# A change to a kernel

A Trainium2 kernel in raw Bass. Each change is traced through the code before it is run; then its result is given, and at the end why.

## The inputs

From the reference program:

~~~python
kernel_name = 'mk_decoder_postln_d1_seqx_r4_cc5b64'
~~~

The reference program's inputs, by name, type and shape:

~~~text
x: float32 [2, 1024, 256]
ctx_1024: float32 [2, 64, 256]
itok_BxSx64_0_2047: int32 [2, 1024, 64]
L0_attn_Wq: float32 [256, 128]
L0_attn_Wk: float32 [256, 128]
L0_attn_Wv: float32 [256, 256]
L0_attn_Wgk1: float32 [256, 16]
L0_attn_Wgk2: float32 [16, 128]
L0_attn_bgk2: float32 [128]
L0_attn_Wg: float32 [256, 256]
L0_attn_gnw: float32 [16]
L0_attn_Wo: float32 [256, 256]
L0_xattn_W_q: float32 [256, 256]
L0_xattn_W_kv_down: float32 [128, 256]
L0_xattn_W_kv_up: float32 [512, 128]
L0_xattn_W_out: float32 [256, 256]
L0_ffn_ln1_g: float32 [256]
L0_ffn_ln1_b: float32 [256]
L0_ffn_ln2_g: float32 [256]
L0_ffn_ln2_b: float32 [256]
L0_ffn_Wq: float32 [256, 256]
L0_ffn_bq: float32 [256]
L0_ffn_Wk: float32 [256, 256]
L0_ffn_bk: float32 [256]
L0_ffn_Wv: float32 [256, 256]
L0_ffn_bv: float32 [256]
L0_ffn_Wo: float32 [256, 256]
L0_ffn_bo: float32 [256]
L0_ffn_Wr: float32 [256, 8]
L0_ffn_br: float32 [8]
L0_ffn_e_w1: float32 [8, 256, 1024]
L0_ffn_e_b1: float32 [8, 1024]
L0_ffn_e_w2: float32 [8, 1024, 256]
L0_ffn_e_b2: float32 [8, 256]
~~~

## The kernel

This version passes the check below. Parts that the changes do not touch are left out, as marked.

~~~python
from contextlib import ExitStack
import concourse.bass as bass
from concourse import mybir
F32 = mybir.dt.float32
F32R = mybir.dt.float32r
BF16 = mybir.dt.bfloat16
I32 = mybir.dt.int32
ALU = mybir.AluOpType
ACT = mybir.ActivationFunctionType
AX = mybir.AxisListType
P = 128
B = 2
T = 1024
N = B * T
D = 256
KD = D // P
H = 16
HD = D // H
DK = 8
LOW = 16
NT = N // P
BLK = 512
NB = N // BLK
TB = BLK // P
NCTX = 64
# ... lines 26 to 31 left out
MASKED = -1e30
HG = P // HD
class Steps:
    def __init__(self, sem, names, before=()):
        self.sem, self.names, self.before = sem, list(names), ["start", *before]
        assert len(set(self.names)) == len(self.names)
    def at(self, name, i=0):
        if name in self.before:
            return self.before.index(name) + 1
        return len(self.before) + i * len(self.names) + self.names.index(name) + 1
    def rounds(self, i):
        return len(self.before) + i * len(self.names)
class Kernel:
# ... lines 45 to 48 left out
    def sb(self, ctx, name, shape, dt=F32):
        return ctx.enter_context(self.nc.sbuf_tensor(name, shape, dt))
    def sem(self, name):
        return self.top.enter_context(self.nc.semaphore(name))
    def steps(self, name, names, before=()):
        return Steps(self.sem(name), names, before)
# ... lines 55 to 57 left out
            self.PS = self.top.enter_context(nc.psum_tensor("PS", [P, 8, BLK], F32))
# ... lines 59 to 62 left out
            self.apart = self.sem("apart")
# ... lines 64 to 118 left out
        sb = lambda n, s, dt=F32: self.sb(c, n, s, dt)
# ... lines 120 to 125 left out
    def gla_setup(self, c):
        nc, a, PS, X, ident, G, R, Wvp = self.nc, self.a, self.PS, self.X, self.ident, self.G, self.headsum, self.Wvp
        sb = lambda n, s, dt=F32: self.sb(c, n, s, dt)
# ... lines 129 to 135 left out
        loads = [(self.Wq, "L0_attn_Wq"), (self.Wk, "L0_attn_Wk"), (self.Wgk1, "L0_attn_Wgk1"), (Wv, "L0_attn_Wv"),
                 (self.Wo, "L0_attn_Wo")]
        n_w = 16 * (len(loads) + 3)
        C = self.steps("g_c", ["zero", "zeror", "eps", "ident", "r1", "r2"])
        S = self.steps("g_pe", [n for k in range(NB) for n in (f"t{k}", f"g{k}")])
        V = self.steps("g_dve", [f"x0{k}" for k in range(NB)] + ["wv0", "wv1"] + [f"gn{k}" for k in range(NB)])
        A = self.steps("g_act", [n for k in range(NB) for n in (f"x1{k}", f"silu{k}")])
# ... lines 143 to 208 left out
        nc, PS, XT = self.nc, self.PS, self.XT
        sb = lambda n, s, dt=F32: self.sb(c, n, s, dt)
        lowT, z, az = sb("lowT", [LOW, BLK]), sb("z", [P, N]), sb("az", [P, N])
        S = self.steps("gg_pe", ["low", "q", "k", "z"])
        A = self.steps("gg_act", ["low", "z", "abs", "q", "exp"])
# ... lines 214 to 234 left out
                    e.wait_ge(A.sem, A.at("low", i))
# ... lines 236 to 241 left out
                    e.wait_ge(S.sem, S.at("low", i))
# ... lines 243 to 278 left out
    def gla_scan(self, c):
        nc, PS, XTp, Wvp = self.nc, self.PS, self.XTp, self.Wvp
        sb = lambda n, s, dt=F32: self.sb(c, n, s, dt)
        self.O = O = sb("O", [P, NT, D])
        with ExitStack() as c2:
            sb2 = lambda n, s, dt=F32: self.sb(c2, n, s, dt)
            kv, hs = sb2("kv", [P, 2, T]), sb2("hs", [P, 2, T])
            R, RW = 5, 3
# ... lines 287 to 293 left out
            C = self.steps("gs_pool", [f"qh{j}" for j in range(HD) if on_pool(j)])
# ... lines 295 to 334 left out
                        def turn(t):
                            e.wait_ge(A.sem, A.at("o3", i))
                            if t >= 2:
                                e.wait_ge(A.sem, A.at(f"tok{t - 2}", i))
                            for g in range(4):
                                last = e.transpose(PS[:, 6 + t % 2, g * P:(g + 1) * P], OT[:, g, t * P:(t + 1) * P], self.ident[:, :])
                            last.then_inc(S.sem, 1)
# ... lines 342 to 409 left out
    def gla_out(self, c):
        idxT, cid, win, L = self.idxT, self.cid, self.win, self.L
        nc, PS, X, O, G = self.nc, self.PS, self.X, self.O, self.G
        sb = lambda n, s, dt=F32: self.sb(c, n, s, dt)
# ... lines 414 to 417 left out
        A = self.steps("go_act", ["ogT1", "sd"])
# ... lines 419 to 421 left out
        R = 8
        assert NB * 4 * 4 == NCTX
        hot, cntT = sb("c_hot", [P, R, T], BF16), sb("c_cntT", [P, T])
        lc, none = sb("c_lc", [P, T // P, P]), sb("c_none", [P, T // P, P])
        CS = self.steps("cc_pe", [f"c{r}" for r in range(R)], before=["zero"])
        CS2 = self.steps("cc_pe2", ["turn"])
        CV = self.steps("cc_dve", [f"hot{r}" for r in range(R)])
# ... lines 429 to 479 left out
                    e.wait_ge(S.sem, S.at("turn", i))
# ... lines 481 to 485 left out
                e.wait_ge(CV2.sem, CV2.at("none"))
# ... lines 487 to 509 left out
                    e.wait_ge(S.sem, S.at("turn", i))
# ... lines 511 to 528 left out
                e.wait_ge(CS2.sem, CS2.at("turn"))
# ... lines 530 to 533 left out
                e.wait_ge(CV2.sem, CV2.at("none"))
# ... lines 535 to 539 left out
        sb = lambda n, s, dt=F32: self.sb(c, n, s, dt)
# ... lines 541 to 543 left out
        self.half = sb("c_half", [P, 2, HD])
# ... lines 545 to 555 left out
        self.C = self.steps("cs_pool", ["z1", "z2", "z3", "z4", "z5", "cid", "m16a", "half_a", "w1", "sa1", "m16b", "half_b", "w2", "sa2"])
# ... lines 557 to 561 left out
    def cross_constants(self, e):
        a, C, s_w, m16, half, win, selaug, cid = self.a, self.C, self.s_cw, self.m16, self.half, self.win, self.selaug, self.cid
# ... lines 564 to 574 left out
        sel = lambda t, op, fill, base, pattern, cm: e.affine_select(out=t, in_=t, compare_op=op, fill=fill, base=base,
                                                                     pattern=pattern, channel_multiplier=cm)
# ... lines 577 to 589 left out
    def cross_setup(self):
        nc, PS = self.nc, self.PS
        WqT, WoutT, Kblk, Vblk, half = self.WqT, self.WoutT, self.Kblk, self.Vblk, self.half
        wq, wout, up, down, ctx = self.wq, self.wout, self.up, self.down, self.ctx
        m16, idx, idxT, s_i, s_w, C = self.m16, self.idx, self.idxT, self.s_i, self.s_cw, self.C
# ... lines 595 to 670 left out
    def cross_blocks(self, c):
        nc, PS, X, L, ident = self.nc, self.PS, self.X, self.L, self.ident
        sb = lambda n, s, dt=F32: self.sb(c, n, s, dt)
# ... lines 674 to 677 left out
        Wq, K = parts("c_Wqp", [P, KD, D]), parts("c_Kp", [P, B, KD, HG, NCTX])
        Lr, identr = sb("c_Lr", [P, B, T // P, NCTX], F32R), sb("c_idr", [P, P], F32R)
# ... lines 680 to 685 left out
        VC = self.steps("cb_const", ["Whi", "Khi", "Wlo", "Klo", "L", "ident"])
# ... lines 687 to 694 left out
        def blocks(e, body):
# ... lines 696 to 698 left out
        with nc.Block() as block:
# ... lines 700 to 703 left out
            def _(e):
                e.sem_inc(S1.sem, 1)
                e.sem_inc(S2.sem, 1)
                def turn(m):
                    e.wait_ge(A1.sem, A1.at("xs", m))
                    self.transposes(e, xs, 0, (0, 1)).then_inc(S1.sem, 1)
# ... lines 710 to 720 left out
                def scores(m, b, i, t):
                    e.wait_ge(V1.sem, V1.at(f"m{t - 2}" if t >= 2 else "qlo1", m))
                    e.wait_ge(A1.sem, A1.at("q1", m))
                    for g in range(KD):
                        bank = PS[:, 2 * (t % 2) + g, :]
                        for n, (u, v) in enumerate(PASSES):
                            e.matmul(bank, qT[b][u][:, g, t * P:(t + 1) * P], K[v][:, b, g, :, :].rearrange("p h c -> p (h c)"),
                                     start=n == 0, stop=False)
                        last = e.matmul(bank, identr[:, :], Lr[:, b, i * TB + t, :].unsqueeze(1).broadcast_to((P, HG, NCTX)),
                                        start=False, stop=True)
                    last.then_inc(S1.sem, 1)
# ... lines 732 to 736 left out
                def exps(m, b, ks):
                    for k in ks:
# ... lines 739 to 744 left out
                        g, bank = k // 4, PS[:, 4 + k % 2, :]
# ... lines 746 to 755 left out
                        e.wait_ge(V2.sem, V2.at("o0", m))
# ... lines 757 to 764 left out
                    e.wait_ge(V2.sem, V2.at("o1", m))
# ... lines 766 to 790 left out
            def _(e):
# ... lines 792 to 796 left out
                    e.wait_ge(S1.sem, S1.at("turn", m))
                    e.activation(xT[0][:, 1, :], PS[:, 1, :], ACT.Copy).then_inc(A1.sem, 1)
                def q1(m, b):
# ... lines 800 to 822 left out
            def _(e):
# ... lines 824 to 835 left out
                    e.wait_ge(S1.sem, S1.at("turn", m))
# ... lines 837 to 845 left out
                    e.wait_ge(V1.sem, V1.at("q0", m))
                    for g in range(KD):
                        if g:
                            e.wait_ge(A1.sem, A1.at("q1", m))
# ... lines 850 to 852 left out
                def maximum(m, t):
                    e.wait_ge(S1.sem, S1.at(f"s{t}", m))
                    e.tensor_reduce(aug[:, t, NCTX:NCTX + H], s_banks(t).rearrange("p b (h c) -> p (b h) c", c=NCTX),
                                            AX.X, ALU.max, negate=True).then_inc(V1.sem, 1)
# ... lines 857 to 898 left out
    def self_attention(self, experts=True):
        nc = self.nc
        self.parts = nc.dram_tensor("qk_parts", (4, B * D, T), F32).ap()
# ... lines 902 to 917 left out
    def qkv(self, c):
        nc, a, PS, X, V_ = self.nc, self.a, self.PS, self.X, self.V
        sb = lambda n, s, dt=F32: self.sb(c, n, s, dt)
# ... lines 921 to 925 left out
        part = [sb(n, [P, KD, BLK], F32R) for n in ("f_qhi", "f_qlo", "f_khi", "f_klo")]
# ... lines 927 to 929 left out
        A = self.steps("f_act", ["hT1", "q", "k"])
# ... lines 931 to 934 left out
        with nc.Block() as block:
            @block.gpsimd
            def _(e):
                e.memset(V_[:, :, :, HD:2 * HD], 1.0).then_inc(s_z, 1)
# ... lines 939 to 957 left out
            def _(e):
# ... lines 959 to 964 left out
                with e.Fori(0, NB) as i:
                    e.wait_ge(S.sem, S.at("turn", i))
# ... lines 967 to 974 left out
            def _(e):
# ... lines 976 to 983 left out
                with e.Fori(0, NB) as i:
                    e.wait_ge(S.sem, S.at("turn", i))
                    e.tensor_copy(hT[:, 0, :], PS[:, 0, :]).then_inc(V.sem, 1)
                    norm(i + 1)
                    for n, (name, src) in enumerate((("q", qf), ("k", kf))):
                        hi, lo = part[2 * n], part[2 * n + 1]
                        e.wait_ge(A.sem, A.at(name, i))
                        e.wait_ge(s_st, 16 + 16 * 4 * i)
                        e.tensor_copy(hi[:, :, :], src[:, :, :]).then_inc(V.sem, 1)
                        e.wait_ge(V.sem, V.at(name + "hi", i))
                        e.tensor_tensor(lo[:, :, :], src[:, :, :], hi[:, :, :].bitcast(F32), ALU.subtract).then_inc(V.sem, 1)
                    e.wait_ge(S.sem, S.at("v", i))
                    e.wait_ge(s_z, 1)
                    e.tensor_tensor(V_[:, bass.ds(i * TB, TB), :, 0:HD], self.pair_banks(6).rearrange("p t (h d) -> p t h d", h=H),
                                           bv[:, :].rearrange("p (h d) -> p h d", h=H).unsqueeze(1).broadcast_to((P, TB, H, HD)), ALU.add).then_inc(V.sem, 1)
            @block.sync
            def _(e):
# ... lines 1001 to 1007 left out
                dst = self.parts.rearrange("q (b g p) t -> q b p g t", b=B, g=KD)
                with e.Fori(0, B) as b:
                    with e.Fori(0, T // BLK) as cc:
                        for n, name in enumerate(("qhi", "qlo", "khi", "klo")):
                            e.wait_ge(V.sem, V.at(name, b * 2 + cc))
                            e.dma_start(dst[n, b, :, :, bass.ds(cc * BLK, BLK)], part[n][:, :, :].bitcast(F32)).then_inc(s_st, 16)
                e.wait_ge(s_st, 16 + 16 * 4 * NB)
    def attend_buffers(self, c):
# ... lines 1016 to 1074 stand in the diff
        VC = self.steps("a_max", [f"c{u}" for u in range(NU)])
# ... lines 1076 to 1084 stand in the diff
            return 2 * ((p + 1 + slot) % 2)
        with nc.Block() as block:
# ... lines 1087 to 1118 stand in the diff
                    for slot, part in slots:
                        r = HALF * r2 + HD * slot
                        e.dma_start(dst[r:r + HD, :, cols].bitcast(F32), parts[part, n, r2, :, :, cols]).then_inc(sem, 16)
            def load_q(e, p, n, h):
                load_part(e, Q[p], ((0, 0), (1, 0), (3, 1)), n, h, (s_low, s_qh)[h][p])
            def load_k(e, p, n, h):
# ... lines 1125 to 1134 stand in the diff
                        e.wait_ge(SE.sem, SE.at(f"e{HIGH_KEYS}", g))
                        e.sem_inc(self.apart, 1)
                        load_k(e, p, g + 2, 1)
                        e.wait_ge(SE.sem, SE.at(f"e{HIGH}", g))
                        e.sem_inc(self.apart, 1)
                        load_q(e, p, g + 2, 1)
                        e.wait_ge(SE.sem, SE.at(f"e{NB_ - 1}", g))
                        e.sem_inc(self.apart, 1)
                        load_k(e, p, g + 2, 0)
                        load_q(e, p, g + 2, 0)
            @block.tensor
# ... lines 1146 to 1282 stand in the diff
                group(NG // 2 - 1, 0, next_two=False)
                group(NG // 2 - 1, 1, next_one=False, next_two=False)
# ... lines 1285 to 1291 stand in the diff
                e.sem_inc(AO.sem, 1)
# ... lines 1293 to 1299 stand in the diff
                def group(i, p, next_one=True):
# ... lines 1301 to 1310 stand in the diff
                            row_half(g + 1, 1 - p, 1 - ROWS_AT.index(b), p)
                with e.Fori(0, NG // 2 - 1) as i:
                    for p in range(2):
                        group(i, p)
                group(NG // 2 - 1, 0)
                group(NG // 2 - 1, 1, next_one=False)
            @block.vector
            def _(e):
                e.sem_inc(VC.sem, 1)
                e.sem_inc(VP.sem, 1)
                e.sem_inc(VR.sem, 1)
# ... lines 1322 to 1339 stand in the diff
                    e.wait_ge(VC.sem, VC.at(f"c{NU - 1}", m))
                    e.tensor_reduce(nm[:, :, :, :].rearrange("p r s q -> p (r s q)"), M[:, :, :, :, :].rearrange("p r s q k -> p (r s q) k"),
                                    AX.X, ALU.min).then_inc(VP.sem, 1)
                    e.wait_ge(VP.sem, VP.at("min", m))
                    e.tensor_copy(part_cols(0), nm[:, :, :, :]).then_inc(VP.sem, 1)
# ... lines 1345 to 1370 stand in the diff
                        group(i, p)
                group(NG // 2 - 1, 0, next_two=False)
                group(NG // 2 - 1, 1, next_one=False, next_two=False)
    def route_buffers(self, c):
        sb = lambda n, s, dt=F32: self.sb(c, n, s, dt)
        self.route_weights = (sb("r_Wo", [P, KD, D]), sb("r_bo", [P, D]), sb("r_g2", [P, D]), sb("r_b2", [P, D]),
                              sb("r_Wr", [P, KD, E]), sb("r_br", [P, E]), sb("r_eb2", [E, D]), self.sem("r_w"), 16 * 7)
    def load_route_weights(self, e):
        a, (Wo, bo, g2, b2, Wr, br, eb2, s_w, _) = self.a, self.route_weights
# ... lines 1380 to 1385 left out
        nc, a, PS, X, OT = self.nc, self.a, self.PS, self.X, self.OT
        sb = lambda n, s, dt=F32: self.sb(c, n, s, dt)
        NG4 = H // 4
        Wo, bo, g2, b2, Wr, br, eb2, s_w, n_w = self.route_weights
        os_, rec, on, onT = sb("r_os", [P, NG4, BLK]), sb("r_rec", [P, TB, H]), sb("r_on", [P, TB, D]), sb("r_onT", [P, KD, BLK])
# ... lines 1391 to 1582 left out
        sb = lambda n, s, dt=F32: self.sb(c, n, s, dt)
# ... lines 1584 to 1603 left out
    def split_next_weights(self, e, i, p, k):
# ... lines 1605 to 1607 left out
        part = slice(h * raw.shape[1] // 2, (h + 1) * raw.shape[1] // 2)
# ... lines 1609 to 1615 left out
    def experts(self, c):
        nc, a, PS, X = self.nc, self.a, self.PS, self.X
        sb = lambda n, s, dt=F32: self.sb(c, n, s, dt)
# ... lines 1619 to 1627 left out
        A = self.steps("x_act", [f"g{f}" for f in fs], ["b1"])
# ... lines 1629 to 1631 left out
        with nc.Block() as block:
            @block.sync
            def _(e):
# ... lines 1635 to 1640 left out
                dst = self.out.rearrange("b (t p) d -> p (b t) d", p=P)
# ... lines 1642 to 1758 left out
~~~

## The check

Each version is built for the chip and then run in the instruction-level simulator with its race detector on. The run must end, and the outputs must be finite and agree with the reference within bounds. A version can fail by a data race, a semaphore race, a deadlock, NaN or inf, wrong values, a read of memory that it has not written, or a refusal by the build. The simulator fills memory that was never written with NaN and refuses most reads of bytes that still belong to an earlier tile. The race detector takes semaphore waits and drains, with what follows from them, as order. Queue order serves between TensorE's matmuls and transposes, except in the row-tile case below; on another engine it does not order a compute instruction's write after an earlier compute instruction's read, whatever the distance. It also counts as data races, when nothing orders them, two engines on one PSUM bank and 32-partition quadrant, reads included; two matmuls from different row tiles of one tiling mode into one bank and quadrant; and two Pool instructions in which different Q7 cores both read or both write the same 16 partitions, the cores being counted from each operand's start partition. A wait on an engine's compute instruction covers its earlier compute instructions. Most reads of SBUF or PSUM bytes last written under another tensor's name are refused, padding included.

## Change 1, to the kernel above

~~~diff
--- before.py
+++ after.py
@@ -1016,59 +1016,65 @@
         sb = lambda n, s, dt=F32: self.sb(c, n, s, dt)
         self.Q = [sb(f"aQ{p}", [P, 2, T], F32R) for p in range(2)]
         self.K = [sb(f"aK{p}", [P, 2, T], F32R) for p in range(2)]
-        self.identr, self.maskq, self.maskk = sb("a_idr", [P, P], F32R), sb("a_mq", [P, P], F32R), sb("a_mk", [P, P], F32R)
+        self.identr, self.maskq = sb("a_idr", [P, P], F32R), sb("a_mq", [P, P], F32R)
+        self.ident2, self.maskq2 = sb("a_id2", [P, 2, P], F32R), sb("a_mq2", [P, 2, P], F32R)
     AUG = 2 * HD
     HALF = P // 2
     def attend_constants(self, e, s):
-        for t in (self.identr[:, :], self.maskq[:, :], self.maskk[:, :], self.Q[0][:, :, :], self.Q[1][:, :, :],
+        for t in (self.identr[:, :], self.maskq[:, :], self.Q[0][:, :, :], self.Q[1][:, :, :],
                   self.K[0][:, :, :], self.K[1][:, :, :]):
             e.memset(t.bitcast(F32), 0.0).then_inc(s, 1)
-        e.wait_ge(s, 7)
+        e.wait_ge(s, 6)
         sel = lambda t, op, fill, pattern, cm: e.affine_select(out=t[:, :], in_=t[:, :], compare_op=op, fill=fill, base=0,
                                                                pattern=pattern, channel_multiplier=cm).then_inc(s, 1)
         sel(self.identr, ALU.not_equal, 1.0, [[-1, P]], 1)
         sel(self.maskq, ALU.is_ge, MASKED, [[-1, P]], 1)
-        sel(self.maskk, ALU.is_ge, MASKED, [[1, P]], -1)
-        e.wait_ge(s, 10)
+        e.wait_ge(s, 8)
         for p in range(2):
             for r in (self.AUG, self.AUG + self.HALF):
                 e.memset(self.K[p][r:r + 2, 0, :].bitcast(F32), 1.0).then_inc(s, 1)
                 e.memset(self.K[p][r:r + 4, 1, :].bitcast(F32), 1.0).then_inc(s, 1)
-        e.wait_ge(s, 18)
+        e.wait_ge(s, 16)
         for p in range(2):
             for r in (self.AUG, self.AUG + self.HALF):
                 e.memset(self.K[p][r:r + 2, 1, :].bitcast(F32), 0.0).then_inc(s, 1)
-        e.wait_ge(s, 22)
+        e.wait_ge(s, 20)
     def attend(self, c):
         nc, PS, V_, OT, Q, K = self.nc, self.PS, self.V, self.OT, self.Q, self.K
         sb = lambda n, s, dt=F32: self.sb(c, n, s, dt)
         NG, NK, G4, HALF, AUG = B * H // 4, T // P, 4, self.HALF, self.AUG
-        NQ = T // BLK
-        assert NQ == 2 and TB == 4
+        assert T // BLK == 2 and TB == 4
         Vs = [sb(f"aV{p}", [P, NK, G4, 2 * HD]) for p in range(2)]
-        Pb = [sb(f"aP{r}", [P, G4, BLK]) for r in range(2)]
-        ORD = (3, 1, 2, 0)
-        M, nm = sb("a_M", [P, 2, 2, NK, 5]), sb("a_nm", [P, 2, 2, NK])
+        Pb, P2 = [sb(f"aP{r}", [P, G4, BLK]) for r in range(2)], sb("aP2", [P, 2, BLK])
+        ORD = (2, 0, 1, 3)
+        M, nm = sb("a_M", [P, 2, 2, NK, 4]), sb("a_nm", [P, 2, 2, NK])
         nmp = sb("a_nmp", [P, NK, P], F32R)
         part_cols = lambda part: nmp[:, :, :].rearrange("p q (r c) -> p r c q", r=2)[:, :, AUG + part:AUG + part + 4:2, :]
         parts = self.parts.rearrange("q (n s r2 r) t -> q n r2 r s t", s=2, r2=2, r=HD)
-        UNITS = [("diag", 1, 0), ("diag", 1, 1), ("three", 1, 0), ("three", 1, 1), ("two", 1, None)]
-        UNITS += [("full", ORD[o] + TB, s) for o in range(4) for s in range(2)]
-        UNITS += [("diag", 0, 0), ("diag", 0, 1), ("three", 0, 0), ("three", 0, 1), ("two", 0, None)]
+        high = [("q3", 1, 0), ("q3", 1, 1), ("q2", 1, 0), ("q2", 1, 1), ("q1", 1, None)]
+        full = [("full", t, s) for t in range(TB, NK) for s in range(2)]
+        low = [("q3", 0, 0), ("q3", 0, 1), ("q2", 0, 0), ("q2", 0, 1), ("q1", 0, None)]
+        UNITS = high + full + low
         NU, AHEAD = len(UNITS), 3
-        FIRST_KLOW = UNITS.index(("full", ORD[0] + TB, 0))
-        FIRST_QLOW = UNITS.index(("diag", 0, 0))
-        QUADS = [("diag", 1), ("three", 1), ("two", 1), (0, 1), (1, 1), (2, 1), (3, 1), ("diag", 0), ("three", 0), ("two", 0)]
-        BANKS = [(k, j) for k, (kind, _) in enumerate(QUADS) for j in range(2 if kind == "two" else G4)]
-        NB_ = len(BANKS)
-        last_bank = [max(b for b, u in enumerate(BANKS) if u[0] == k) for k in range(len(QUADS))]
+        FIRST_FULL, FIRST_LOW = len(high), len(high) + len(full)
+        QUADS = [("k0", 1), ("k1", 1), ("k2", 1), (0, 1), (1, 1), (2, 1), (3, 1), ("k0", 0), ("k1", 0), ("k2", 0)]
+        BANKS = [(k, j) for k, (kind, _) in enumerate(QUADS) for j in range(2 if kind == "k2" else G4)]
+        NB_, NQD = len(BANKS), len(QUADS)
+        last_bank = [max(b for b, u in enumerate(BANKS) if u[0] == k) for k in range(NQD)]
         HIGH_KEYS, HIGH = last_bank[2], last_bank[6]
         assert NU == 18 and NB_ == 36
-        CHUNKS = {3: 2, 12: 3, 20: 3, 28: 0, 29: 0, 30: 0, 31: 0, 38: 0}
-        TURN_AT, ROWS_AT = 31, (33, 34)
+        diagonal = [k for k, (kind, _) in enumerate(QUADS) if kind in ("k0", "k1", "k2")]
+        buf = {k: P2 for k, (kind, _) in enumerate(QUADS) if kind == "k2"}
+        for n, k in enumerate(k for k in range(NQD) if k not in buf):
+            buf[k] = Pb[n % 2]
+        before_in_buf = {k: next(x for x in [*range(k - 1, -1, -1), *range(NQD - 1, k - 1, -1)] if buf[x] is buf[k]) for k in range(NQD)}
+        UNIT_AT = {3: 3, 4: 4, **{FIRST_FULL + n: 6 + 2 * n for n in range(8)}, 13: 22, 14: 23, 15: 25, 16: 26, 17: 28, 18: 30, 19: 33, 20: 37}
+        TURN_AT, ROWS_AT = 31, (31, 32)
+        PV_AT = [7, 11, 13, 15, 19, 23, 27, 33, 37, 38]
         SE = self.steps("a_e", [f"e{b}" for b in range(NB_)])
-        SC = self.steps("a_c", [f"c{u}" for u in range(NU)] + ["T"])
-        SP = self.steps("a_pv", [f"pv{k}" for k in range(len(QUADS))], before=[f"none{k}" for k in range(len(QUADS))])
+        SC = self.steps("a_c", [f"c{u}" for u in range(NU)])
+        ST = self.steps("a_turn", ["T"])
+        SP = self.steps("a_pv", [f"pv{k}" for k in range(NQD)], before=[f"none{k}" for k in range(NQD)])
         A = self.steps("a_p", [f"p{b}" for b in range(NB_)])
         AO = self.steps("a_o1", ["o1"])
         AR = self.steps("a_ar", ["high", "low"])
@@ -1076,9 +1082,9 @@
         VP = self.steps("a_parts", ["min", "hi", "lo"])
         VR = self.steps("a_vr", ["high", "low"])
         VO = self.steps("a_o0", ["o0"], before=["none"])
-        C0 = self.steps("a_zero", ["nmp", "M"])
-        CZ = self.steps("a_z", ["high", "low"])
-        CV = self.steps("a_vs", ["vs"])
+        C0 = self.steps("a_zero", ["nmp", "M", "vs0"])
+        C = self.steps("a_pool", ["vs", "s0", "t1", "s1", "s2", "zhigh", "s7", "t8", "s8", "s9", "zlow"])
+        s_two = self.sem("a_two")
         s_kh, s_qh, s_low = ([self.sem(f"a_{w}{p}") for p in range(2)] for w in ("kh", "qh", "low"))
         n_half = 16 * 6
         def ring(p, slot):
@@ -1087,32 +1093,72 @@
             @block.gpsimd
             def _(e):
                 e.sem_inc(C0.sem, 1)
-                e.sem_inc(CZ.sem, 1)
-                e.sem_inc(CV.sem, 1)
+                e.sem_inc(C.sem, 1)
                 self.load_route_weights(e)
                 e.memset(nmp[:, :, :].bitcast(F32), 0.0).then_inc(C0.sem, 1)
                 e.memset(M[:, :, :, :, :], -MASKED).then_inc(C0.sem, 1)
-                e.tensor_copy(Vs[0][:, :, :, :], V_[:, 0:NK, 0:G4, :]).then_inc(CV.sem, 1)
-                def values_of(g, p):
+                e.wait_ge(C0.sem, C0.at("M"))
+                e.tensor_copy(Vs[0][:, :, :, :], V_[:, 0:NK, 0:G4, :]).then_inc(C0.sem, 1)
+                e.wait_ge(C0.sem, C0.at("vs0"))
+                def after(name, g):
+                    n = C.names.index(name)
+                    e.wait_ge(C.sem, C.at(C.names[n - 1], g if n else g - 1))
+                def values_next(g, p):
                     n = g + 1
-                    e.wait_ge(SP.sem, SP.at("pv9", g - 1))
-                    e.wait_ge(CZ.sem, CZ.at("low", g - 1))
+                    e.wait_ge(SP.sem, SP.at(f"pv{NQD - 1}", g - 1))
+                    after("vs", g)
                     e.sem_inc(self.apart, 1)
-                    e.tensor_copy(Vs[1 - p][:, :, :, :], V_[:, bass.ds((n // 4) * NK, NK), bass.ds((n % 4) * G4, G4), :]).then_inc(CV.sem, 1)
+                    e.tensor_copy(Vs[1 - p][:, :, :, :], V_[:, bass.ds((n // 4) * NK, NK), bass.ds((n % 4) * G4, G4), :]).then_inc(C.sem, 1)
+                def triangle(g, k):
+                    kind, x = QUADS[k][0], buf[k]
+                    if kind == "k0":
+                        blocks = [x[:, :, 0:P]]
+                    elif kind == "k1":
+                        blocks = [x[:, :, 0:P], x[:, :, 3 * P:4 * P]]
+                    else:
+                        blocks = [x[:, :, :].rearrange("p j (s n) -> p (j s) n", s=2)[:, :, 0:P]]
+                    e.wait_ge(A.sem, A.at(f"p{last_bank[k]}", g))
+                    after(f"t{k}" if kind == "k1" else f"s{k}", g)
+                    e.sem_inc(self.apart, 1)
+                    for n, y in enumerate(blocks):
+                        if n:
+                            e.wait_ge(C.sem, C.at(f"t{k}", g))
+                            e.sem_inc(self.apart, 1)
+                        e.affine_select(out=y, in_=y, compare_op=ALU.is_ge, fill=0.0, base=0, pattern=[[0, G4], [1, P]],
+                                        channel_multiplier=-1).then_inc(C.sem, 1)
+                def zero_rows(g, p, h):
+                    e.wait_ge(SE.sem, SE.at(f"e{HIGH if h else NB_ - 1}", g))
+                    after("zhigh" if h else "zlow", g)
+                    e.sem_inc(self.apart, 1)
+                    for r in (AUG, AUG + HALF):
+                        last = e.memset(Q[p][r:r + 4, :, h * BLK:(h + 1) * BLK].bitcast(F32), 0.0)
+                    last.then_inc(C.sem, 1)
+                def group(i, p, next_one=True, next_two=True):
+                    g = i * 2 + p
+                    if next_one:
+                        values_next(g, p)
+                    else:
+                        after("vs", g)
+                        e.sem_inc(C.sem, 1)
+                    for k in diagonal[:3]:
+                        triangle(g, k)
+                    if next_two:
+                        zero_rows(g, p, 1)
+                    else:
+                        after("zhigh", g)
+                        e.sem_inc(C.sem, 1)
+                    for k in diagonal[3:]:
+                        triangle(g, k)
+                    if next_two:
+                        zero_rows(g, p, 0)
+                    else:
+                        after("zlow", g)
+                        e.sem_inc(C.sem, 1)
                 with e.Fori(0, NG // 2 - 1) as i:
                     for p in range(2):
-                        g = i * 2 + p
-                        values_of(g, p)
-                        for cols, name, b in ((slice(BLK, T), "high", HIGH), (slice(0, BLK), "low", NB_ - 1)):
-                            e.wait_ge(SE.sem, SE.at(f"e{b}", g))
-                            if name == "high":
-                                e.wait_ge(CV.sem, CV.at("vs", g + 1))
-                            else:
-                                e.wait_ge(CZ.sem, CZ.at("high", g))
-                            e.sem_inc(self.apart, 1)
-                            e.memset(Q[p][AUG:AUG + 4, :, cols].bitcast(F32), 0.0)
-                            e.memset(Q[p][AUG + HALF:AUG + HALF + 4, :, cols].bitcast(F32), 0.0).then_inc(CZ.sem, 1)
-                values_of(NG - 2, 0)
+                        group(i, p)
+                group(NG // 2 - 1, 0, next_two=False)
+                group(NG // 2 - 1, 1, next_one=False, next_two=False)
             def load_part(e, dst, slots, n, h, sem):
                 cols = slice(h * BLK, (h + 1) * BLK)
                 for r2 in range(2):
@@ -1125,10 +1171,16 @@
                 load_part(e, K[p], ((0, 2), (1, 3), (3, 2)), n, h, (s_low, s_kh)[h][p])
             @block.sync
             def _(e):
-                for p in range(2):
-                    for h in (1, 0):
-                        load_k(e, p, p, h)
-                        load_q(e, p, p, h)
+                for h in (1, 0):
+                    load_k(e, 0, 0, h)
+                    load_q(e, 0, 0, h)
+                for r2 in range(2):
+                    for h in range(2):
+                        for src, dst in ((self.identr, self.ident2), (self.maskq, self.maskq2)):
+                            e.dma_start(dst[HALF * r2:HALF * (r2 + 1), h, :].bitcast(F32), src[HALF * h:HALF * (h + 1), :].bitcast(F32)).then_inc(s_two, 16)
+                for h in (1, 0):
+                    load_k(e, 1, 1, h)
+                    load_q(e, 1, 1, h)
                 with e.Fori(0, NG // 2 - 1) as i:
                     for p in range(2):
                         g = i * 2 + p
@@ -1146,137 +1198,166 @@
             def _(e):
                 e.sem_inc(SE.sem, 1)
                 e.sem_inc(SC.sem, 1)
-                e.sem_inc(SP.sem, 1 + len(QUADS))
+                e.sem_inc(ST.sem, 1)
+                e.sem_inc(SP.sem, 1 + NQD)
                 tile = lambda t: slice(t * P, (t + 1) * P)
-                def chunk(q, u, r2, m, slot, p, loads):
-                    kind, h, s = UNITS[u]
-                    R, bank = slice(HALF * r2, HALF * r2 + HALF), PS[:, ring(p, slot) + r2, :]
-                    if u == 0 and r2 == 1:
-                        e.wait_ge(s_kh[q], loads)
-                        e.wait_ge(s_qh[q], loads)
-                    if u == FIRST_KLOW and r2 == 1:
-                        e.wait_ge(s_low[q], 2 * loads)
-                    if kind == "full":
-                        last = e.matmul(bank, Q[q][R, s, tile(h)], K[q][R, s, 0:BLK], start=True, stop=True)
-                    elif kind == "diag":
-                        for o in range(4):
-                            t = TB * h + ORD[o]
-                            e.matmul(bank[:, tile(o)], Q[q][R, s, tile(t)], K[q][R, s, tile(t)], start=o == 0, stop=False)
-                        last = e.matmul(bank.rearrange("p (c n) -> p c n", c=4), self.identr[:, :],
-                                        self.maskq[:, :].unsqueeze(1).broadcast_to((P, 4, P)), start=False, stop=True)
-                    elif kind == "three":
-                        k0 = h * BLK
-                        e.matmul(bank[:, 0:3 * P], Q[q][R, s, tile(TB * h + 3)], K[q][R, s, k0:k0 + 3 * P], start=True, stop=True)
-                        last = e.matmul(bank[:, 3 * P:4 * P], Q[q][R, s, tile(TB * h + 1)], K[q][R, s, k0:k0 + P], start=True, stop=True)
-                    else:
-                        k0 = h * BLK
-                        for s in range(2):
-                            last = e.matmul(bank[:, 2 * P * s:2 * P * (s + 1)], Q[q][R, s, tile(TB * h + 2)], K[q][R, s, k0:k0 + 2 * P], start=True, stop=True)
-                    if r2 == 0:
-                        last.then_inc(SC.sem, 1)
+                rows_of = lambda r2: slice(HALF * r2, HALF * r2 + HALF)
                 def ring_free(m, u):
-                    if u >= 2:
-                        e.wait_ge(VC.sem, VC.at(f"c{u - 2}", m))
+                    if u == 0:
+                        e.wait_ge(VC.sem, VC.at(f"c{NU - 2}", m - 1))
                     elif u == 1:
+                        e.wait_ge(VC.sem, VC.at("c0", m))
+                    elif u == 2:
                         e.wait_ge(AR.sem, AR.at("low", m - 1))
                         e.wait_ge(VR.sem, VR.at("low", m - 1))
                     else:
-                        e.wait_ge(VC.sem, VC.at(f"c{NU - 1}", m - 1))
+                        e.wait_ge(VC.sem, VC.at(f"c{u - 2}", m))
+                def unit_full(u, r2, q, slot, p):
+                    kind, t, s = UNITS[u]
+                    last = e.matmul(PS[:, ring(p, slot) + r2, :], Q[q][rows_of(r2), s, tile(t)], K[q][rows_of(r2), s, 0:BLK], start=True, stop=True)
+                    if r2 == 0:
+                        last.then_inc(SC.sem, 1)
+                def unit_diagonal(u, q, slot, p):
+                    kind, h, s = UNITS[u]
+                    bank = [PS[:, ring(p, slot) + r2, :] for r2 in range(2)]
+                    k0 = h * BLK
+                    def scores(r2, c0, s, t, w):
+                        R = rows_of(r2)
+                        e.matmul(bank[r2][:, c0:c0 + w], Q[q][R, s, tile(t)], K[q][R, s, k0:k0 + w], start=c0 == 0, stop=False)
+                    def mask(r2, part, cols):
+                        R = rows_of(r2)
+                        n = cols.shape[1]
+                        return e.matmul(cols, self.ident2[R, part, :], self.maskq2[R, part, :].unsqueeze(1).broadcast_to((HALF, n, P)), start=False, stop=part == 1)
+                    quarters = [x.rearrange("p (c n) -> p c n", n=P) for x in bank]
+                    if kind == "q3":
+                        for r2 in (1, 0):
+                            scores(r2, 0, s, TB * h + 3, 4 * P)
+                        cols = [x[:, 3:4, :] for x in quarters]
+                    elif kind == "q2":
+                        for r2 in (1, 0):
+                            scores(r2, 0, s, TB * h + 2, 3 * P)
+                        for r2 in (1, 0):
+                            scores(r2, 3 * P, s, TB * h, P)
+                        cols = [x[:, 2:4, :] for x in quarters]
+                    else:
+                        for s in range(2):
+                            for r2 in (1, 0):
+                                scores(r2, 2 * P * s, s, TB * h + 1, 2 * P)
+                        cols = [x[:, 1:4:2, :] for x in quarters]
+                    for part in range(2):
+                        for r2 in (1, 0):
+                            last = mask(r2, part, cols[r2])
+                    last.then_inc(SC.sem, 1)
                 def turn(m, slot, p):
                     e.wait_ge(VP.sem, VP.at("lo", m))
                     for qt in range(NK):
                         last = e.matmul(PS[:, ring(p, slot) + qt // TB, tile(qt % TB)], nmp[:, qt // TB * TB + ORD.index(qt % TB), :], self.identr[:, :],
                                         start=True, stop=True)
-                    last.then_inc(SC.sem, 1)
+                    last.then_inc(ST.sem, 1)
                 def scores(b, q, m, first=False):
                     k, j = BANKS[b]
                     kind, h = QUADS[k]
-                    bank, r2 = PS[:, 4 + b % 3, :], j % 2
-                    R, q0 = slice(HALF * r2, HALF * r2 + HALF), h * BLK
+                    bank, R, s = PS[:, 4 + b % 3, :], rows_of(j % 2), j // 2
+                    q0 = h * BLK
                     if b in (0, HIGH + 1):
                         e.wait_ge(AR.sem, AR.at("low" if b else "high", m))
                         e.wait_ge(VR.sem, VR.at("low" if b else "high", m))
                     if not first:
                         e.wait_ge(A.sem, A.at(f"p{(b - 3) % NB_}", m if b >= 3 else m - 1))
-                    if kind == "diag":
-                        for o in range(TB):
-                            t = TB * h + o
-                            e.matmul(bank[:, tile(o)], K[q][R, j // 2, tile(t)], Q[q][R, j // 2, tile(t)], start=o == 0, stop=False)
-                        last = e.matmul(bank.rearrange("p (c n) -> p c n", c=4), self.identr[:, :],
-                                        self.maskk[:, :].unsqueeze(1).broadcast_to((P, 4, P)), start=False, stop=True)
-                    elif kind == "three":
-                        e.matmul(bank[:, P:BLK], K[q][R, j // 2, tile(TB * h)], Q[q][R, j // 2, q0 + P:q0 + BLK], start=True, stop=True)
-                        last = e.matmul(bank[:, 0:P], K[q][R, j // 2, tile(TB * h + 2)], Q[q][R, j // 2, q0 + 3 * P:q0 + BLK], start=True, stop=True)
-                    elif kind == "two":
+                    if kind == "k1":
+                        e.matmul(bank[:, 0:3 * P], K[q][R, s, tile(TB * h + 1)], Q[q][R, s, q0 + P:q0 + BLK], start=True, stop=True)
+                        last = e.matmul(bank[:, 3 * P:BLK], K[q][R, s, tile(TB * h + 3)], Q[q][R, s, q0 + 3 * P:q0 + BLK], start=True, stop=True)
+                    elif kind == "k2":
                         for s in range(2):
-                            last = e.matmul(bank[:, 2 * P * s:2 * P * (s + 1)], K[q][R, s, tile(TB * h + 1)], Q[q][R, s, q0 + 2 * P:q0 + BLK], start=True, stop=True)
+                            last = e.matmul(bank[:, 2 * P * s:2 * P * (s + 1)], K[q][R, s, tile(TB * h + 2)], Q[q][R, s, q0 + 2 * P:q0 + BLK], start=True, stop=True)
                     else:
-                        last = e.matmul(bank, K[q][R, j // 2, tile(kind)], Q[q][R, j // 2, q0:q0 + BLK], start=True, stop=True)
+                        last = e.matmul(bank, K[q][R, s, tile(TB * h if kind == "k0" else kind)], Q[q][R, s, q0:q0 + BLK], start=True, stop=True)
                     last.then_inc(SE.sem, 1)
-                def pv(k, half, p, m):
+                def pv(k, p, m):
                     kind, h = QUADS[k]
-                    end = (k == len(QUADS) - 1 or QUADS[k + 1][1] != h)
-                    if half == 0:
+                    if k in diagonal:
+                        e.wait_ge(C.sem, C.at(f"s{k}", m))
+                    else:
                         e.wait_ge(A.sem, A.at(f"p{last_bank[k]}", m))
-                        if k == 0:
-                            e.wait_ge(CV.sem, CV.at("vs", m))
-                            e.wait_ge(VO.sem, VO.at("o0", m - 1))
-                        elif k == 7:
-                            e.wait_ge(AO.sem, AO.at("o1", m))
-                    if kind == "diag":
-                        moves = [(TB * h + o, o * P, o * P, P) for o in ((0, 1), (2, 3))[half]]
-                    elif kind == "three":
-                        moves = [((TB * h, P, P, 3 * P), (TB * h + 2, 0, 3 * P, P))[half]]
-                    elif kind == "two":
-                        moves = [(TB * h + 1, None, 2 * P, 2 * P)]
+                    if k == 0:
+                        e.wait_ge(VO.sem, VO.at("o0", m - 1))
+                    elif k == diagonal[3]:
+                        e.wait_ge(AO.sem, AO.at("o1", m))
+                    if kind == "k1":
+                        moves = ((TB * h + 1, 0, P, 3 * P), (TB * h + 3, 3 * P, 3 * P, P))
+                    elif kind == "k2":
+                        moves = ((TB * h + 2, None, 2 * P, 2 * P),)
                     else:
-                        moves = [(kind, half * 2 * P, half * 2 * P, 2 * P)]
+                        moves = ((TB * h if kind == "k0" else kind, 0, 0, BLK),)
                     for kt, src, dst, w in moves:
                         for j in range(G4):
-                            x = Pb[k % 2][:, j, src:src + w] if src is not None else Pb[k % 2][:, j % 2, (j // 2) * w:(j // 2 + 1) * w]
+                            x = buf[k][:, j, src:src + w] if src is not None else buf[k][:, j % 2, (j // 2) * w:(j // 2 + 1) * w]
                             last = e.matmul(PS[32 * j:32 * j + 32, 7, dst:dst + w], Vs[p][:, kt, j, :], x,
-                                            start=kind == "diag" and dst == 0, stop=end, skip_group_check=True)
-                    if half == 1 or kind == "two":
-                        last.then_inc(SP.sem, 1)
+                                            start=kind == "k0", stop=k in (6, NQD - 1), skip_group_check=True)
+                    last.then_inc(SP.sem, 1)
+                def warm(n):
+                    for _ in range(n):
+                        e.matmul(PS[:, 7, :].rearrange("p (c n) -> p c n", n=P), self.identr[:, :], self.identr[:, :].unsqueeze(1).broadcast_to((P, 4, P)), start=True, stop=True)
+                def unit(u, q, slot, p):
+                    if UNITS[u][0] == "full":
+                        for r2 in (1, 0):
+                            unit_full(u, r2, q, slot, p)
+                    else:
+                        unit_diagonal(u, q, slot, p)
+                e.wait_ge(s_two, 16 * 8)
                 for u in range(NU):
+                    if u == 0:
+                        e.wait_ge(s_kh[0], n_half)
+                        e.wait_ge(s_qh[0], n_half)
+                    if u == FIRST_FULL:
+                        e.wait_ge(s_low[0], 2 * n_half)
                     if u >= 2:
-                        ring_free(0, u)
-                    for r2 in (1, 0):
-                        chunk(0, u, r2, 0, u - AHEAD, 1, n_half)
-                turn(0, NU - AHEAD, 1)
+                        e.wait_ge(VC.sem, VC.at(f"c{u - 2}", 0))
+                    unit(u, 0, u - AHEAD, 1)
+                    if u >= AHEAD:
+                        warm(2)
                 for u in range(AHEAD):
                     ring_free(1, u)
-                    for r2 in (1, 0):
-                        chunk(1, u, r2, 1, NU - AHEAD + 1 + u, 1, n_half)
+                    if u == 0:
+                        e.wait_ge(s_kh[1], n_half)
+                        e.wait_ge(s_qh[1], n_half)
+                    unit(u, 1, NU - AHEAD + u + (u > 0), 1)
+                    if u == 0:
+                        turn(0, NU - AHEAD + 1, 1)
                 for b in range(3):
                     scores(b, 0, 0, True)
                 def group(i, p, next_one=True, next_two=True):
                     g = i * 2 + p
-                    def next_chunk(u, r2):
-                        m, uu = (g + 1, u) if u < NU else (g + 2, u - NU)
-                        if r2 == 1:
-                            ring_free(m, uu)
-                            if uu == 0:
-                                e.wait_ge(CZ.sem, CZ.at("high", g))
-                            if uu == FIRST_QLOW:
-                                e.wait_ge(CZ.sem, CZ.at("low", g - 1))
-                        chunk(1 - p if u < NU else p, uu, r2, m, u - AHEAD + (u >= NU), p, n_half * (i + 1 + (p == 1 or u >= NU)))
-                    c = 2 * AHEAD
                     for b in range(3, NB_ + 3):
                         if b < NB_:
                             scores(b, p, g)
                         elif next_one:
                             scores(b - NB_, 1 - p, g + 1)
-                        for _ in range(CHUNKS.get(b, 1)):
-                            if next_one and c < 2 * NU or next_two and c < 2 * (NU + AHEAD):
-                                next_chunk(c // 2, 1 - c % 2)
-                            c += 1
+                        for n, at in UNIT_AT.items():
+                            if n < NU and not next_one or n >= NU and not next_two:
+                                continue
+                            m, u, q = (g + 1, n, 1 - p) if n < NU else (g + 2, n - NU, p)
+                            slot = n - AHEAD + (n > NU)
+                            if b == at:
+                                ring_free(m, u)
+                                if u == 0:
+                                    e.wait_ge(s_kh[q], n_half * (i + 2))
+                                    e.wait_ge(s_qh[q], n_half * (i + 2))
+                                    e.wait_ge(C.sem, C.at("zhigh", g))
+                                elif u == FIRST_FULL:
+                                    e.wait_ge(s_low[q], 2 * n_half * (i + 1 + p))
+                                elif u == FIRST_LOW:
+                                    e.wait_ge(C.sem, C.at("zlow", g - 1))
+                                if UNITS[u][0] == "full":
+                                    unit_full(u, 1, q, slot, p)
+                                else:
+                                    unit_diagonal(u, q, slot, p)
+                            elif b == at + 1 and UNITS[u][0] == "full":
+                                unit_full(u, 0, q, slot, p)
                         if b == TURN_AT and next_one:
-                            turn(g + 1, NU - AHEAD, p)
-                        for k in range(len(QUADS)):
-                            if 0 <= b - last_bank[k] - 2 < (1 if QUADS[k][0] == "two" else 2):
-                                pv(k, b - last_bank[k] - 2, p, g)
-                    assert c == 2 * (NU + AHEAD)
+                            turn(g + 1, NU - AHEAD + 1, p)
+                        if b in PV_AT:
+                            pv(PV_AT.index(b), p, g)
                 with e.Fori(0, NG // 2 - 1) as i:
                     for p in range(2):
                         group(i, p)
@@ -1285,7 +1366,7 @@
             def rows(q, r2, h, p):
                 r = AUG + HALF * r2
                 return (Q[q][r:r + 4, :, h * BLK:(h + 1) * BLK],
-                        PS[r:r + 4, ring(p, NU - AHEAD) + h, :].unsqueeze(1).broadcast_to((4, 2, BLK)))
+                        PS[r:r + 4, ring(p, NU - AHEAD + 1) + h, :].unsqueeze(1).broadcast_to((4, 2, BLK)))
             @block.scalar
             def _(e):
                 e.sem_inc(A.sem, 1)
@@ -1293,7 +1374,7 @@
                 e.sem_inc(AR.sem, 1)
                 def row_half(m, q, h, p):
                     if h:
-                        e.wait_ge(SC.sem, SC.at("T", m))
+                        e.wait_ge(ST.sem, ST.at("T", m))
                     e.activation(*rows(q, 0, h, p), ACT.Copy).then_inc(AR.sem, 1)
                 row_half(0, 0, 1, 1)
                 row_half(0, 0, 0, 1)
@@ -1301,10 +1382,10 @@
                     g = i * 2 + p
                     for b, (k, j) in enumerate(BANKS):
                         if j == 0:
-                            e.wait_ge(SP.sem, SP.at(f"pv{(k - 2) % len(QUADS)}", g if k >= 2 else g - 1))
+                            e.wait_ge(SP.sem, SP.at(f"pv{before_in_buf[k]}", g if before_in_buf[k] < k else g - 1))
                         e.wait_ge(SE.sem, SE.at(f"e{b}", g))
-                        e.activation(Pb[k % 2][:, j, :], PS[:, 4 + b % 3, :], ACT.Exp).then_inc(A.sem, 1)
-                        if b == last_bank[7]:
+                        e.activation(buf[k][:, j, :], PS[:, 4 + b % 3, :], ACT.Exp).then_inc(A.sem, 1)
+                        if b == PV_AT[6] + 2:
                             e.wait_ge(SP.sem, SP.at("pv6", g))
                             e.activation(OT[:, g, BLK:2 * BLK], PS[:, 7, :], ACT.Copy).then_inc(AO.sem, 1)
                         if next_one and b in ROWS_AT:
@@ -1322,18 +1403,18 @@
                 e.sem_inc(VO.sem, 2)
                 e.wait_ge(C0.sem, C0.at("M"))
                 def maximum(m, u, slot, p):
-                    kind, h, s = UNITS[u]
+                    kind, t, s = UNITS[u]
                     pair = PS[:, ring(p, slot):ring(p, slot) + 2, :]
-                    quarters = pair.rearrange("p b (c n) -> p b c n", c=4)
                     if kind == "full":
-                        o = ORD.index(h - TB)
-                        dst, src = M[:, :, s, TB + o, (o + 1) % 2], pair
-                    elif kind == "diag":
-                        dst, src = M[:, :, s, TB * h:TB * h + TB, 3], quarters
-                    elif kind == "three":
-                        dst, src = M[:, :, s, :, :].rearrange("p r q k -> p r (q k)")[:, :, 5 * TB * h:5 * TB * h + 7:2], quarters
+                        o = ORD.index(t - TB)
+                        dst, src = M[:, :, s, TB + o, min(o, 1)], pair
+                    elif kind == "q3":
+                        dst, src = M[:, :, s, TB * t + ORD.index(3), 0], pair
+                    elif kind == "q2":
+                        dst = M[:, :, s, :, :].rearrange("p r q k -> p r (q k)")[:, :, 4 * TB * t + 1:4 * TB * t + 5]
+                        src = pair.rearrange("p b (c n) -> p b c n", c=4)
                     else:
-                        dst, src = M[:, :, :, TB * h + 2, 0], pair.rearrange("p b (c n) -> p b c n", c=2)
+                        dst, src = M[:, :, :, TB * t + ORD.index(1), 0], pair.rearrange("p b (c n) -> p b c n", c=2)
                     e.wait_ge(SC.sem, SC.at(f"c{u}", m))
                     e.tensor_reduce(dst, src, AX.X, ALU.max, negate=True).then_inc(VC.sem, 1)
                 def max_parts(m):
@@ -1345,26 +1426,27 @@
                     e.wait_ge(VP.sem, VP.at("hi", m))
                     e.tensor_tensor(part_cols(1), nm[:, :, :, :], part_cols(0).bitcast(F32), ALU.subtract).then_inc(VP.sem, 1)
                 def row_halves(m, q, p):
-                    e.wait_ge(SC.sem, SC.at("T", m))
+                    e.wait_ge(ST.sem, ST.at("T", m))
                     for h in (1, 0):
                         e.tensor_copy(*rows(q, 1, h, p)).then_inc(VR.sem, 1)
+                def over_the_border(m, q, p, next_two):
+                    max_parts(m)
+                    if next_two:
+                        maximum(m + 1, 0, NU - AHEAD, p)
+                    row_halves(m, q, p)
+                    if next_two:
+                        for u in range(1, AHEAD):
+                            maximum(m + 1, u, NU - AHEAD + 1 + u, p)
                 for u in range(NU):
                     maximum(0, u, u - AHEAD, 1)
-                max_parts(0)
-                row_halves(0, 0, 1)
-                for u in range(AHEAD):
-                    maximum(1, u, NU - AHEAD + 1 + u, 1)
+                over_the_border(0, 0, 1, True)
                 def group(i, p, next_one=True, next_two=True):
                     g = i * 2 + p
                     if next_one:
                         for u in range(AHEAD, NU):
                             maximum(g + 1, u, u - AHEAD, p)
-                        max_parts(g + 1)
-                        row_halves(g + 1, 1 - p, p)
-                    if next_two:
-                        for u in range(AHEAD):
-                            maximum(g + 2, u, NU - AHEAD + 1 + u, p)
-                    e.wait_ge(SP.sem, SP.at("pv9", g))
+                        over_the_border(g + 1, 1 - p, p, next_two)
+                    e.wait_ge(SP.sem, SP.at(f"pv{NQD - 1}", g))
                     e.tensor_copy(OT[:, g, 0:BLK], PS[:, 7, :]).then_inc(VO.sem, 1)
                 with e.Fori(0, NG // 2 - 1) as i:
                     for p in range(2):
~~~

### Trace

1. The diff in order.
 - Buffers: `maskk` goes; `ident2` and `maskq2` [P,2,P] arrive; constant counts drop to 6, 8, 16, 20.
 - `attend` plan: new `ORD`, `M` last dim 4, `P2`, `UNITS`, `QUADS`, `buf`, `before_in_buf`, `UNIT_AT`, `PV_AT`, and steps `ST` and `C` in place of `CZ`/`CV`.
 - Pool: one chain `C` carrying value copies, triangular selects on the exponentials, and zeroing of Q rows.
 - Sync: eight copies into `ident2`/`maskq2` on `s_two`, between the loads for p=0 and those for p=1.
 - TensorE: `unit_full`, `unit_diagonal`, `warm`, new `scores`/`pv`, a turn between units 0 and 1 of the next head group.
 - ScalarE: `buf[k]`, `ST`. VectorE: new destinations in `M`, `over_the_border`.

2. Constants. The memsets cover identr, maskq, two Q and two K: 6. Two selects give 8, eight memsets 16, four more 20. Each wait equals its count. Callers' waits are in left-out lines, so nothing is concluded about them. The SBUF growth is 2 KiB of duplicates, 4 KiB of `P2`, less 512 and 128 bytes; the total cannot be formed.

3. Is every byte of `ident2` written before use? The copies take r2 in 0,1 and h in 0,1, 64 partitions each, both tensors: 8 DMAs, 128 increments. TensorE waits `s_two` at `16 * 8`, the full total, before any unit. The destination rows of half r2, part h hold source rows 64h..64h+63. Summing parts 0 and 1 gives the complete identity-transposed times mask. Closed.

4. Row tiles. `unit_diagonal` reads `rows_of(r2)` for scores and for both mask parts, and writes only `bank[r2]`. `unit_full` keeps the same pairing. Each ring bank therefore sees one 64-row tile. Banks 4 to 6 alternate j%2, but `scores` waits `A.at(p{b-3})` before reuse. `turn`, `warm` and `pv` use all 128 rows.

5. Accumulation flags. The q2 unit starts at c0=0 with 384 columns, then writes columns 384..511 with `start=False`. By the Trainium skill's PSUM page, the first start clears the whole bank's bits, so that write overwrites; the masks then add on quarters 2 and 3. q1 does likewise at 0 and 256, masks on quarters 1 and 3. q3 masks quarter 3. For pv, k0 starts with all 512 columns in each quadrant 32j, and later products only add.

6. `M` against `ORD=(2,0,1,3)`. Position 0 is tile 2: q2 fills flat 1,2,3 and full fills 0 (`min(0,1)`). Flat 4 is position 1, tile 0, entry 0, which is q2's last quarter. Position 2 is tile 1 and position 3 is tile 3, entry 0 each; full uses entry 1. Unused entries keep 1e30 and lose the minimum. Source and destination shapes are [P,2,4] for q2, [P,2,2] for q1, [P,2] otherwise. `turn` indexes with the same `ORD.index`.

7. Ring slots. Prologue p=1: unit 17 has slot 14, banks 0-1; next unit 0 slot 15, banks 2-3; turn slot 16, banks 0-1; unit 1 slot 17, banks 2-3; unit 2 slot 18, banks 0-1; group p=0 unit 3 slot 0, banks 2-3. Waits: unit 0 on c16 of m-1, turn on `lo` (after c17), unit 1 on c0, unit 2 on AR and VR low, unit 3 on c1. In a group, n=18,19,20 give slots 15,17,18, and `rows` uses slot 16. VectorE uses the same slots. Closed.

8. Can the turn deadlock? In group g unit 18 issues at b=30, turn at b=31, unit 19 at 33, unit 20 at 37. VectorE runs max_parts(g+1), maximum(g+2,0), row_halves, then units 1 and 2. Unit 0 stands before the turn on TensorE and needs nothing that VectorE does after its wait for it; the turn needs only `lo`, which precedes it. ScalarE waits for T after p31 and p31 does not need the turn. Unit 20 needs AR low, produced after p32. `scores` at b=36 needs the high rows, also produced. No cycle.

9. Exponential buffers. Last banks are 3,7,9,13,17,21,25,29,33,35. `before_in_buf` is 0→7, 1→8, 2→9 (previous group), 3→0, 4→1, 5→3, 6→4, 7→5, 8→6, 9→2. p10 needs pv0 (b=7) before scores 13; p18 needs pv3 (b=15) before scores 21; p26 needs pv5 (23) before 29; p30 needs pv6 (27) before 33. o1 follows p29 and pv6; pv7 at b=33 waits for it. pv9 at b=38 needs s9, hence p35, whose scores were issued at b=35. Closed.

10. Pool chain. Names: vs,s0,t1,s1,s2,zhigh,s7,t8,s8,s9,zlow. At g=0 `after("vs",0)` is 1-11+11 = 1, the initial increment. Is there a Q7 clash between a memset starting at partition 32 and a select starting at 0? `zhigh` waits s2, s7 waits zhigh, vs waits zlow of g-1, and k1's second block waits t1. All are separated. Last groups replace skipped work by a wait and an increment, keeping 11 per group.

11. Select geometry. Keep where n-p>=0, so key is at most query. k0 masks columns 0:P, k1 0:P and 3P:4P (tiles 1 and 3), k2 the first P of each 256. pv reads after `s{k}`, which covers the exponentials through Pool's wait. Values for group m precede s0 of m; for m=0 Pool waits `vs0` itself. Large unmasked exponentials are replaced by 0.0; an overflow would need a future score over 88 above the allowed maximum, which nothing printed suggests.

12. Q and K reuse. Unit 0 of g+2 waits `n_half*(i+2)`: one prologue load plus i+1, correct. s_low uses i+1+p: m=1 needs one load, m=2 two; both match. Zeroed rows: high waits e25, unit 0 waits zhigh g; low waits e35, the low units at n=13 wait zlow g-1, the group that last used Q[1-p]. The DMA rows skip slot 2, so zeroing and loading are disjoint.

13. VectorE reuse of M: `max_parts` waits `min` before maximum(m+1,0) writes M. ScalarE reads turn partitions 32-35 and VectorE 96-99, different quadrants. `warm` on bank 7 precedes the first pv on TensorE, and k0 restarts the bank.

14. Forecast: no fault found. The riskiest new access is the in-place Pool select on the exponentials between ScalarE and TensorE; `A.at(p{last_bank})` before and `C.at(s{k})` after close it. Remaining risk lies in unseen callers, the space total and overflow in unmasked exponentials.

Verdict before the run: it passes the check (chance of passing: 80 in 100).

### Result

The version passed the check. It also gave the right result on a Trainium2 chip.

## Why change 1 passed

A near version failed with a semaphore race:

~~~text
SemaphoreRace: PE (I-5246) waits for semaphore $168 a_pool >= 72, which can be met by Pool (I-3810) (incremented it to 72) and also by Pool (I-3811) (incremented it to 73): on hardware the wait may pass after either.
~~~

From that version to this one:

~~~diff
--- before.py
+++ after.py
@@ -1139,4 +1139,5 @@
                         values_next(g, p)
                     else:
+                        after("vs", g)
                         e.sem_inc(C.sem, 1)
                     for k in diagonal[:3]:
@@ -1145,4 +1146,5 @@
                         zero_rows(g, p, 1)
                     else:
+                        after("zhigh", g)
                         e.sem_inc(C.sem, 1)
                     for k in diagonal[3:]:
@@ -1151,4 +1153,5 @@
                         zero_rows(g, p, 0)
                     else:
+                        after("zlow", g)
                         e.sem_inc(C.sem, 1)
                 with e.Fori(0, NG // 2 - 1) as i:
~~~

The fragile place is the Pool chain `C`, where TensorE waits on exact counts. It has 11 names after one starting increment, so `C.at("s2", 6)` is 1 + 66 + 5 = 72 and `C.at("zhigh", 6)` is 73. Group 6 is `group(NG // 2 - 1, 0, next_two=False)`. It does no zeroing, and a bare `e.sem_inc(C.sem, 1)` stands in for `zhigh`.

In the near version nothing held that increment until the `s2` select had completed. The message says so: the PE wait for `a_pool >= 72` could be met by Pool I-3810 or by I-3811. By the counts above these are the `s2` select and the bare increment, with `pv(2, ...)`, which waits for `C.at("s2", 6)`, as the waiter. The wait could then pass before the triangle in `P2` was zeroed.

Here `after("zhigh", g)` waits for 72 first, so 73 cannot arrive early. `after("vs", g)` guards group 7's stand-in, and `after("zlow", g)` guards those of groups 6 and 7. No message shows those two places failing.

The rule comes from the message: a wait must not be one that an increment it does not count can meet, unless that increment is ordered after the ones it counts. The Trainium skill's PSUM page supports it for the chip: a sequencer-only increment can fire while earlier engine work is in flight. The chip run of this version was right; the near version on a chip is not run.

The trace in hindsight. The forecast was right. Step 10 decided it: "Last groups replace skipped work by a wait and an increment, keeping 11 per group". The wait is exactly what the near version lacked; it had the increment. It did not work out the count at risk, 72 against 73. Step 14 left open the unseen callers, the space total and overflow in the unmasked exponentials. The pass settles that this build fits and that these inputs do not overflow in the simulator's run. Step 2's caller waits rested on left-out lines, as does what orders step 3's copies after the constants are written.

To carry over. When a skipped instruction in a counted semaphore chain is replaced by a bare `sem_inc` and the preceding step is a compute instruction, check that the engine first waits for the preceding step's count or drains explicitly, or that the increment is ordered after every wait for that count. Otherwise a consumer of that compute step can be released by the stand-in.
